# Final combine stage re-pipelined with per-batch result buffers and doubled gate/up PSUM banks; dispatch scatters in the attention stage spaced wider

A Trainium2 kernel in raw Bass, reviewed for correctness before it was run.

## The reference

~~~python
import numpy as np
import jax
import jax.numpy as jnp
def _softmax(x, axis=-1):
    return jax.nn.softmax(x, axis=axis)
def _gelu(x):
    return jax.nn.gelu(x, approximate=True)
def _silu(x):
    return jax.nn.silu(x)
def _sigmoid(x):
    return jax.nn.sigmoid(x)
def _layernorm(x, axis=-1, eps=1e-05):
    m = jnp.mean(x, axis=axis, keepdims=True)
    v = jnp.var(x, axis=axis, keepdims=True)
    return (x - m) / jnp.sqrt(v + eps)
def _scatter_add(tgt, idx, src, axis=0):
    return tgt.at[idx].add(src)
def _segment_sum(src, seg, n):
    return jax.ops.segment_sum(src, seg, n)
kernel_name = 'mk_macaron_d1_jaxref_r8_10a83b'
def setup_inputs(seed: int=0):
    np.random.seed(seed)
    _w = jnp.asarray
    def _L0_attn_setup():
        import jax, jax.numpy as jnp
        import numpy as np
        D_MODEL = 128
        N_HEADS = 16
        HEAD_DIM = D_MODEL // N_HEADS
        MAX_LEN = 256
        BATCH = 2
        SEQ = 256
        key = jax.random.key(seed)
        ks = jax.random.split(key, 10)
        s = 1.0 / np.sqrt(D_MODEL)
        inp = {'x': jax.random.normal(ks[0], (BATCH, SEQ, D_MODEL), dtype=jnp.float32), 'Wq': jax.random.uniform(ks[1], (D_MODEL, D_MODEL), jnp.float32, -s, s), 'bq': jax.random.uniform(ks[2], (D_MODEL,), jnp.float32, -s, s), 'Wk': jax.random.uniform(ks[3], (D_MODEL, D_MODEL), jnp.float32, -s, s), 'bk': jax.random.uniform(ks[4], (D_MODEL,), jnp.float32, -s, s), 'Wv': jax.random.uniform(ks[5], (D_MODEL, D_MODEL), jnp.float32, -s, s), 'bv': jax.random.uniform(ks[6], (D_MODEL,), jnp.float32, -s, s), 'Wo': jax.random.uniform(ks[7], (D_MODEL, D_MODEL), jnp.float32, -s, s), 'bo': jax.random.uniform(ks[8], (D_MODEL,), jnp.float32, -s, s), 'rel_emb': jax.random.normal(ks[9], (MAX_LEN * 2 - 1, HEAD_DIM), dtype=jnp.float32)}
        return inp
    _L0_attn_in = _L0_attn_setup()
    def _L0_ffn_setup():
        import jax, jax.numpy as jnp
        import numpy as np
        LN_EPS = 1e-05
        def _swiglu(h, w_gate_up, w_down):
            gu = h @ w_gate_up.T
            gate, up = jnp.split(gu, 2, axis=-1)
            return jax.nn.silu(gate) * up @ w_down.T
        key = jax.random.key(seed)
        ks = jax.random.split(key, 6)
        d_model, d_ff, E = (128, 512, 8)
        shared_d_ff = d_ff // 4
        routed_d_ff = d_ff - shared_d_ff
        B, S = (4, 256)
        x = jax.random.normal(ks[0], (B, S, d_model), dtype=jnp.float32)
        ln_gamma = jnp.ones((d_model,), jnp.float32)
        ln_beta = jnp.zeros((d_model,), jnp.float32)
        router_w = jax.random.normal(ks[1], (E, d_model), jnp.float32) * 0.02
        gate_up_w = jax.random.normal(ks[2], (E, 2 * routed_d_ff, d_model), jnp.float32) * (1.0 / np.sqrt(d_model))
        down_w = jax.random.normal(ks[3], (E, d_model, routed_d_ff), jnp.float32) * (1.0 / np.sqrt(routed_d_ff))
        shared_gate_up_w = jax.random.normal(ks[4], (2 * shared_d_ff, d_model), jnp.float32) * (1.0 / np.sqrt(d_model))
        shared_down_w = jax.random.normal(ks[5], (d_model, shared_d_ff), jnp.float32) * (1.0 / np.sqrt(shared_d_ff))
        return dict(x=x, ln_gamma=ln_gamma, ln_beta=ln_beta, router_w=router_w, gate_up_w=gate_up_w, down_w=down_w, shared_gate_up_w=shared_gate_up_w, shared_down_w=shared_down_w)
    _L0_ffn_in = _L0_ffn_setup()
    _d = {'L0_attn_x': _L0_attn_in['x'], 'L0_attn_Wq': _L0_attn_in['Wq'], 'L0_attn_bq': _L0_attn_in['bq'], 'L0_attn_Wk': _L0_attn_in['Wk'], 'L0_attn_bk': _L0_attn_in['bk'], 'L0_attn_Wv': _L0_attn_in['Wv'], 'L0_attn_bv': _L0_attn_in['bv'], 'L0_attn_Wo': _L0_attn_in['Wo'], 'L0_attn_bo': _L0_attn_in['bo'], 'L0_attn_rel_emb': _L0_attn_in['rel_emb'], 'L0_ffn_ln_gamma': _L0_ffn_in['ln_gamma'], 'L0_ffn_ln_beta': _L0_ffn_in['ln_beta'], 'L0_ffn_router_w': _L0_ffn_in['router_w'], 'L0_ffn_gate_up_w': _L0_ffn_in['gate_up_w'], 'L0_ffn_down_w': _L0_ffn_in['down_w'], 'L0_ffn_shared_gate_up_w': _L0_ffn_in['shared_gate_up_w'], 'L0_ffn_shared_down_w': _L0_ffn_in['shared_down_w']}
    _x0 = _d['L0_attn_x']
    _d['L0_attn_x'] = jax.random.normal(jax.random.fold_in(jax.random.key(seed), 1), (16, 512, 128), dtype=_x0.dtype)
    del _x0
    return _d
def reference(L0_attn_x, L0_attn_Wq, L0_attn_bq, L0_attn_Wk, L0_attn_bk, L0_attn_Wv, L0_attn_bv, L0_attn_Wo, L0_attn_bo, L0_attn_rel_emb, L0_ffn_ln_gamma, L0_ffn_ln_beta, L0_ffn_router_w, L0_ffn_gate_up_w, L0_ffn_down_w, L0_ffn_shared_gate_up_w, L0_ffn_shared_down_w):
    def _L0_attn_ref(x, Wq, bq, Wk, bk, Wv, bv, Wo, bo, rel_emb):
        import jax, jax.numpy as jnp
        import numpy as np
        D_MODEL = 128
        N_HEADS = 16
        HEAD_DIM = D_MODEL // N_HEADS
        MAX_LEN = 256
        BATCH = 2
        SEQ = 256
        B, L, _ = x.shape
        def lin(x, W, b):
            return jnp.einsum('bld,ed->ble', x, W) + b
        def split_heads(t):
            return t.reshape(B, L, N_HEADS, HEAD_DIM).transpose(0, 2, 1, 3)
        q = split_heads(lin(x, Wq, bq))
        k = split_heads(lin(x, Wk, bk))
        v = split_heads(lin(x, Wv, bv))
        r = jnp.arange(L)
        idx = r[None, :] - r[:, None] + (MAX_LEN - 1)
        rel = rel_emb[idx]
        qk = jnp.einsum('bhld,bhrd->bhlr', q, k) / np.sqrt(HEAD_DIM)
        qk = qk + jnp.einsum('bhld,lrd->bhlr', q, rel)
        att = jax.nn.softmax(qk, axis=-1)
        out = jnp.einsum('bhlr,bhrd->bhld', att, v)
        out = out.transpose(0, 2, 1, 3).reshape(B, L, D_MODEL)
        return lin(out, Wo, bo)
    def _L0_ffn_ref(x, ln_gamma, ln_beta, router_w, gate_up_w, down_w, shared_gate_up_w, shared_down_w):
        import jax, jax.numpy as jnp
        import numpy as np
        LN_EPS = 1e-05
        def _swiglu(h, w_gate_up, w_down):
            gu = h @ w_gate_up.T
            gate, up = jnp.split(gu, 2, axis=-1)
            return jax.nn.silu(gate) * up @ w_down.T
        B, S, D = x.shape
        E = router_w.shape[0]
        top_k = 2
        xt = x.reshape(-1, D)
        mu = jnp.mean(xt, axis=-1, keepdims=True)
        var = jnp.mean(jnp.square(xt - mu), axis=-1, keepdims=True)
        normed = (xt - mu) * jax.lax.rsqrt(var + LN_EPS) * ln_gamma + ln_beta
        logits = normed.astype(jnp.float32) @ router_w.T
        probs = jax.nn.softmax(logits, axis=-1)
        top_v, top_i = jax.lax.top_k(probs, top_k)
        gates = jax.nn.softmax(top_v, axis=-1)
        comb = jnp.sum(jax.nn.one_hot(top_i, E, dtype=gates.dtype) * gates[..., None], axis=1)
        out = jnp.zeros_like(normed)
        for e in range(E):
            y = _swiglu(normed, gate_up_w[e], down_w[e])
            out = out + comb[:, e, None] * y
        out = out + _swiglu(normed, shared_gate_up_w, shared_down_w)
        return out.reshape(B, S, D)
    x = L0_attn_x
    x = x + 0.5 * _L0_ffn_ref(_layernorm(x, axis=-1), L0_ffn_ln_gamma, L0_ffn_ln_beta, L0_ffn_router_w, L0_ffn_gate_up_w, L0_ffn_down_w, L0_ffn_shared_gate_up_w, L0_ffn_shared_down_w)
    x = x + _L0_attn_ref(_layernorm(x, axis=-1), L0_attn_Wq, L0_attn_bq, L0_attn_Wk, L0_attn_bk, L0_attn_Wv, L0_attn_bv, L0_attn_Wo, L0_attn_bo, L0_attn_rel_emb)
    x = x + 0.5 * _L0_ffn_ref(_layernorm(x, axis=-1), L0_ffn_ln_gamma, L0_ffn_ln_beta, L0_ffn_router_w, L0_ffn_gate_up_w, L0_ffn_down_w, L0_ffn_shared_gate_up_w, L0_ffn_shared_down_w)
    return x
_drawn_inputs = setup_inputs
def setup_inputs(seed=0):
    import zlib
    import numpy as np
    out = dict(_drawn_inputs(seed))
    spreads = {'L0_ffn_ln_gamma': (1.0, 0.2), 'L0_ffn_ln_beta': (0.0, 0.1)}
    factors = {'L0_attn_bq': 3.994, 'L0_attn_bk': 8.0}
    for name, (base, spread) in spreads.items():
        noise = np.random.default_rng([zlib.crc32(name.encode()), seed]).standard_normal(out[name].shape)
        drawn = base * np.exp(spread * noise) if base else spread * noise
        out[name] = jnp.asarray(drawn.astype(out[name].dtype))
    for name, factor in factors.items():
        out[name] = (out[name] * factor).astype(out[name].dtype)
    return out
~~~

## The kernel before

This version passed the check below.

Parts that the change does not touch are left out, as marked.

~~~python
from contextlib import ExitStack
import numpy as np
import concourse.bass as bass
from concourse import mybir
F32 = mybir.dt.float32
F32R = mybir.dt.float32r
BF16 = mybir.dt.bfloat16
I32 = mybir.dt.int32
U32 = mybir.dt.uint32
ALU = mybir.AluOpType
ACT = mybir.ActivationFunctionType
AX = mybir.AxisListType.X
P = 128
D = 128
B, L = 16, 512
TOK = B * L
NT = TOK // P
JT = L // P
NB = NT // JT
E, FF, SFF = 8, 384, 128
TOPK = 2
FC = FF // P
TR = 2 * P
REG = TOK + TR
ET = (TOPK * TOK) // TR + E - 1
DX = D + 1
NPAD = (TR // P) * E
SPARE = NPAD + (TR // P) * (ET - (TOPK * TOK) // TR)
EARLY = 4
NA = EARLY * TOPK * 8 * P // TR - E
JP = 2 * JT
H, HD = 16, 8
MAXLEN = 256
LN_EPS = 1e-5
A8 = 8
NQ = L // A8
GT = 16
NG = NQ // GT
RELW = L + NQ - 1
KEYS32 = L // 32
REC = 3 * L
RING = 2
NPAIR = 3
BANKS = 2 * NPAIR
NS = 4
AHEAD = 2
VAT = (5, 9, 13, 17)
XT = 14
XN = 12
NORM = (VAT[-1] - GT) // 2 + 2
NTILE = B * NQ
EARLY_B = 14
NA_B = EARLY_B * TOPK * JT * P // TR - E
AT_O, AT_ADD, AT_STATS, AT_AGGR, AT_ROOT, AT_ROWS, AT_COPY = 28, 38, 38, 40, 50, 48, 52
AT_TURN, AT_LOGITS, AT_TOP, AT_EXP, AT_PICK, AT_RANK, AT_PLACE, AT_SEND = 54, 58, 62, 63, 64, 82, 86, 96
class Sems:
    def __init__(self, nc, ctx, prefix):
        self.nc, self.ctx, self.prefix, self.made = nc, ctx, prefix, {}
    def __call__(self, name):
        if name not in self.made:
            self.made[name] = self.ctx.enter_context(self.nc.semaphore(f"{self.prefix}_{name}"))
# ... lines 62 to 102 left out
def build(nc, T):
    with ExitStack() as top:
        def sb(ctx, name, shape, dt=F32):
            return ctx.enter_context(nc.sbuf_tensor(name, shape, dt))
        def ps(ctx, name, shape):
            return ctx.enter_context(nc.psum_tensor(name, shape, F32))
        def dram(name, shape):
            return nc.dram_tensor(name, shape, F32).ap()
        XR = sb(top, "residual", [P, NT, D])
# ... lines 112 to 121 left out
        K = dict(nc=nc, T=T, sb=sb, ps=ps, XR=XR, ident=ident, mhalf=mhalf, eps=eps, gam=gam, bet=bet, xd=xd, yd=yd,
# ... lines 123 to 141 left out
        K["s_in0"] = top.enter_context(nc.semaphore("qkv_in0"))
        with ExitStack() as c:
            R = gates(K, c, "f1", F32R)
            route(K, "f1", R)
            combine(K, "f1", R)
        with ExitStack() as c:
            R = gates(K, c, "f2", None)
            attention(K, "f2", R)
            finish(K, "f2", R)
def gates(K, c, tag, split):
    nc, sb = K["nc"], K["sb"]
    R = dict(
        DD=sb(c, tag + "_pdiff", [P, NT]),
# ... lines 155 to 162 left out
    R["s_ga"] = [c.enter_context(nc.semaphore(f"{tag}c_loaded{q}")) for q in range(4)]
    R["Y"] = [[K["Os"][TOPK * q + k][:, 0:L].rearrange("p (j d) -> p j d", d=D) for k in range(TOPK)] for q in range(2)]
    return R
def route(K, tag, R):
# ... lines 167 to 172 left out
    NS = TR // P
    XR8, YR = 8, 24
    WCH = E * 2 * FF // NB
    NR = 8
    with ExitStack() as c:
# ... lines 178 to 187 left out
        M = [sb(c, f"{tag}_M{q}", [P, JP, E], BF16) for q in range(2)]
# ... lines 189 to 216 left out
        S = Sems(nc, c, tag)
# ... lines 218 to 228 left out
        SX = Sems(nc, c, xtag)
# ... lines 230 to 233 left out
        KA, KC, KD, KE, KN, KB = 8, JT, 18, 8, 12, 1 + TOPK
        KR = KN + 1
        NW0, NW, NLATE = 4, 10, 11 + 2 * A8
        SC = 16 * TOPK * JT
        PAIRS = NB // 2
# ... lines 239 to 644 left out
        def _(act):
# ... lines 646 to 659 left out
            def normalize(s):
                wait(act, (s_rs, KR * (s // 2 + 1)), (s_sc[s % 4], SC * ((s - NR) // 4 + 1)))
                for j in range(JT):
                    t = JT * s + j
                    nc.scalar.activation(n0[0][s % NR][:, j, 0:D], XR[:, t, :], ACT.Identity, bias=shift[:, t:t + 1],
                                         scale=rs[:, t:t + 1]).then_inc(s_Ca, 1)
            def copy_rows(s):
                act.wait_ge((s_C, s_Ca)[s % 2], KC * (s // 2 + 1))
                nc.scalar.activation(n0[1][s % NR][:, :, 0:D], n0[0][s % NR][:, :, 0:D], ACT.Copy).then_inc(s_nb, 1)
                for k in range(TOPK):
                    nc.scalar.activation(n0[k][s % NR][:, :, D], tid[:, k, tokens(s)], ACT.Copy).then_inc(s_nb, 1)
            def gate(s):
                wait(act, (s_gu, s + 1), (s_h, s - 1))
                nc.scalar.activation(sg[s % 2][:], psG[:], ACT.Silu).then_inc(s_sg, 1)
            normalize(1)
            for p in range(PAIRS):
# ... lines 676 to 712 left out
            for k in range(2):
                weights(Step(0, k, XR8), 0)
            act.wait_ge(s_gu, NB)
            act.wait_ge(s_h, NB)
            def emit(s):
                if s.on(1, ET):
                    xf(s, 1)
                if s.on(0, ET):
                    q = s.slot(0, 2)
                    wait(act, (x_gu, s.n(1)), (x_h, 2 * s.n(-1)))
                    nc.scalar.activation(xsg[q][:, 0:2, :], psGU[q][0], ACT.Silu).then_inc(x_sg, 1)
                    nc.scalar.activation(xsg[q][:, 2, :], psGU[q][1][:, 0, :], ACT.Silu).then_inc(x_sg, 1)
                if s.on(2, ET):
                    weights(s, 2)
# ... lines 727 to 733 left out
        def _(pe):
# ... lines 735 to 740 left out
            def transposes(s):
                wait(pe, ((s_C, s_Ca)[s % 2], KC * (s // 2 + 1)), (s_nT, s - 1))
                for j in range(JT):
                    t = nc.tensor.transpose(psT[s % 2][:, j * P:(j + 1) * P], n0[0][s % NR][:, j, 0:D], ident[:])
                t.then_inc(s_tp, 1)
            def logits(s):
                wait(pe, (s_nT, s + 1), (s_D, KD * (s // 2 - 1) + 2 if s >= 2 else 0))
                for j in range(JT):
                    at = (s % 2 * JT + j) * E
# ... lines 750 to 752 left out
            def gate_up(s):
                wait(pe, (s_sg, s), (s_h, s))
                nc.tensor.matmul(psG[:], sgT[:], nT[s % 2][:], start=True, stop=True)
                nc.tensor.matmul(psU[:], suT[:], nT[s % 2][:], start=True, stop=True).then_inc(s_gu, 1)
            def down(s):
                wait(pe, (s_h, s + 1), (s_add, s))
                for j in range(JT):
                    t = nc.tensor.matmul(psY[:, j, :], h[s % 2][:, j * P:(j + 1) * P], sdT[:], start=True, stop=True)
                t.then_inc(s_dn, 1)
            def ranks(p):
                mk = M[p % 2]
# ... lines 764 to 772 left out
            def tx(s, off):
                q = s.slot(off)
                wait(pe, (s_ld[q], 16 * (s.lap(off) + 1)), (s_xf, s.n(off)))
                if isinstance(s.i, int) and s.n(off) == 0:
                    pe.wait_ge(s_nT, NB)
                for g in range(NS):
                    m = nc.tensor.transpose(psX[:, g, :], Xs[s.slot(off, XR8)][:, g, 0:D], ident[:])
# ... lines 780 to 808 left out
            wait(pe, (s_wd, 16), (s_wl, 1))
            wait(pe, (s_nT, NB), (s_D, KD * PAIRS), (s_E, KE * PAIRS))
            def emit(s):
                if s.on(1, ET):
                    tx(s, 1)
                if s.on(0, ET):
                    q = s.slot(0, 2)
                    if isinstance(s.i, int) and s.n() == 1:
                        wait(pe, (s_sg, NB), (s_h, NB))
                    wait(pe, (s_hl, 3 * s.n(1)))
                    for k in range(FC):
# ... lines 820 to 843 left out
def load_batch(sp, K, b, tiles, sem, which):
    KT, QA, QB, VT = tiles
# ... lines 846 to 867 left out
def combine(K, tag, R):
# ... lines 869 to 872 left out
    with ExitStack() as c:
        Y = R["Y"] + [[sb(c, f"{tag}_Y{q}{k}", [P, JT, D]) for k in range(TOPK)] for q in range(2, 4)]
        S = Sems(nc, c, tag)
# ... lines 876 to 878 left out
        KC, KA = 2 * JT, 2 * JT
# ... lines 880 to 888 left out
        KN = 4
# ... lines 890 to 900 left out
        def _(sp):
            yv = yd[0:TOPK * TOK, :].rearrange("(k n p) d -> p k n d", k=TOPK, p=P)
            def load(s, off):
                q = s.slot(off)
                wait(sp, (s_cb, KC * s.n(off - 3)))
                for k in range(TOPK):
                    sp.dma_start(Y[q][k][:], yv[:, k, bass.ds(JT * s.n(off), JT), :]).then_inc(s_ga[q], 16)
            def emit(s):
                if s.on(2, NB):
                    load(s, 2)
                if s.on(-3, NB):
                    q, b = s.slot(-3), s.n(-3)
                    wait(sp, (s_f, 3 * s.n(-2)), (s_r, s.n(-2)))
                    sp.dma_start(rec[bass.ds(b, 1), :, :].rearrange("a p n -> (a p) n"), rc[q][:]
                                 ).then_inc(s_st[q], 16)
            run_steps(sp, 0, NB - 4, 4, NB - 4, emit)
            for n in range(NB - 4, NB + 3):
                emit(Step(n // 4, n % 4))
                if n < NB:
                    if n == NB - 4:
                        sp.wait_ge(s_st[0], 16)
                    load_batch(sp, K, 0, (K["KT0"], K["QA0"], K["QB0"], K["VT0"]), K["s_in0"], range(n % 4, 21, 4))
            for q in range(4):
                sp.wait_ge(s_st[q], 16 * (NB // 4))
        @block.gpsimd
        def _(pool):
            def emit(s):
                if s.on(-1, NB):
                    q = s.slot(-1)
                    wait(pool, (s_A, KA * s.n()), (s_rs, KN * s.n(-1)))
                    nc.gpsimd.tensor_tensor(ve[:], mv[q][:, :, 1], eps[:], ALU.add).then_inc(s_rs, 1)
                    nc.gpsimd.tensor_scalar(nm[:], mv[q][:, :, 0], -1.0, None, ALU.mult).then_inc(s_rs, 1)
                    wait(pool, (s_rs, KN * s.n(-1) + 2), (s_C, JT * s.n(-4)))
                    nc.gpsimd.tensor_tensor(rs[q][:], ve[:], mhalf[:], ALU.pow).then_inc(s_rs, 1)
                    wait(pool, (s_rs, KN * s.n(-1) + 3))
                    nc.gpsimd.tensor_tensor(sh[q][:], nm[:], rs[q][:], ALU.mult).then_inc(s_rs, 1)
            run_steps(pool, 0, NB + 1, 4, NB, emit)
        @block.vector
        def _(dve):
            def emit(s):
                if s.on(-1, NB):
                    q = s.slot(-1)
                    wait(dve, (s_ga[q], 16 * TOPK * (s.lap(-1) + 1)))
                    for k, gate in ((0, G1), (1, G2)):
                        for j in range(JT):
                            t = JT * s.n(-1) + j
                            x = XR[:, bass.ds(t, 1), :].rearrange("p o d -> p (o d)")
                            nc.vector.scalar_tensor_tensor(out=x, in0=Y[q][k][:, j, :], scalar=gate[:, bass.ds(t, 1)],
                                                           in1=x, op0=ALU.mult, op1=ALU.add).then_inc(s_cb, 1)
                        wait(dve, (s_cb, KC * s.n(-1) + JT * (k + 1)))
                if s.on(-1, NB):
                    wait(dve, (s_A, KA * s.n(-1)))
                if s.on(-1, NB):
                    for j in range(JT):
                        nc.vector.bn_stats(st[:, j, :], flat(XR[:, bass.ds(JT * s.n(-1) + j, 1), :])).then_inc(s_A, 1)
                    wait(dve, (s_A, KA * s.n(-1) + JT))
                if s.on(-1, NB):
                    for j in range(JT):
                        nc.vector.bn_aggr(mv[s.slot(-1)][:, j, :], st[:, j, :]).then_inc(s_A, 1)
                if s.on(-3, NB):
                    q, q2 = s.slot(-3), s.slot(-3, 2)
                    wait(dve, (s_f, 3 * s.n(-2)), (s_st[q], 16 * s.lap(-3)))
                    nc.vector.transpose(rc[q][:, 2 * L:3 * L], Vf[q2][:]).then_inc(s_r, 1)
            for n in range(NB + 3):
                emit(Step(n // 4, n % 4))
        @block.scalar
        def _(act):
            nc.scalar.activation(bks[:], bk[:], ACT.Copy, scale=isq).then_inc(s_bk, 1)
            act.wait_ge(s_bk, 1)
            def emit(s):
                if s.on(-2, NB):
                    q2 = s.slot(-2, 2)
                    wait(act, (s_tp, s.n(-1)), (s_mm, 3 * s.n(-2)))
                    nc.scalar.activation(xT[:], psT[:], ACT.Copy).then_inc(s_xT, 1)
                if s.on(-1, NB):
                    q = s.slot(-1)
                    wait(act, (s_rs, KN * s.n()), (s_tp, s.n(-2)))
                    for j in range(JT):
                        nc.scalar.activation(xn[s.slot(-1, 2)][:, j, :], flat(XR[:, bass.ds(JT * s.n(-1) + j, 1), :]),
                                             ACT.Identity, bias=sh[q][:, j:j + 1], scale=rs[q][:, j:j + 1]).then_inc(s_C, 1)
                if s.on(-2, NB):
                    q = s.slot(-2)
                    wait(act, (s_r, s.n(-3)), (s_st[q], 16 * s.lap(-2)))
                    r = rc[q]
                    for n, (dst, bias, scale) in enumerate(((r[:, 0:L], bq, 1.0), (r[:, L:2 * L], bks, isq),
# ... lines 986 to 991 left out
        def _(pe):
# ... lines 993 to 995 left out
            def emit(s):
                if s.on(-2, NB):
                    wait(pe, (s_C, JT * s.n(-1)), (s_xT, s.n(-2)))
                    for j in range(JT):
                        m = nc.tensor.transpose(psT[:, j * P:(j + 1) * P], xn[s.slot(-2, 2)][:, j, :], ident[:])
                    m.then_inc(s_tp, 1)
                    wait(pe, (s_xT, s.n(-1)), (s_f, 3 * s.n(-2)))
                    for n, w in enumerate((wq, wk, wv)):
                        nc.tensor.matmul(psQ[n][:], w[:], xT[:], start=True, stop=True).then_inc(s_mm, 1)
            keep_busy(36)
            run_steps(pe, 0, NB + 2, 4, NB, emit)
            keep_busy(24)
def attention(K, tag, R2):
    nc, T, sb, ps, rec, ident, gam, bet, xd, yd = (K[k] for k in ("nc", "T", "sb", "ps", "rec", "ident", "gam", "bet", "xd", "yd"))
    with ExitStack() as c:
# ... lines 1011 to 1026 left out
        KT = [b[:, 0:2 * L].rearrange("p (c n) -> p c n", c=2) for b in batch]
        QA, QB = ([b[:, k * L:(k + 2) * L].rearrange("p (c a t) -> p c a t", c=2, a=A8) for b in batch] for k in (2, 4))
        VT = [b[:, 6 * L:] for b in batch]
        SK, SR = ([stats_home[:, (k * NS + s) * P:(k * NS + s + 1) * P].rearrange("p (c h a) -> p c h a", c=2, h=A8)
# ... lines 1031 to 1033 left out
        PT = [home.rearrange("p (r t h a) -> p r t h a", r=KEYS32, t=GT, h=4)
              for home in (weights[:, 16384 // 4:49152 // 4], results[:, 0:32768 // 4])]
        W = [home.rearrange("p (h r k d) -> p h r k d", h=4, r=KEYS32, k=4)
# ... lines 1037 to 1040 left out
        X = [sb(c, f"recip_spread{s}", [P, GT, A8]) for s in range(2)]
        ri = sb(c, "out_recip", [P, 2, GT, A8])
        OT = [sb(c, f"attn_out{s}", [P, A8, NQ]) for s in range(2)]
# ... lines 1044 to 1049 left out
        NR = 3
# ... lines 1051 to 1054 left out
        M = sb(c, tag + "_M", [P, JP, E], BF16)
# ... lines 1056 to 1068 left out
        UP, MAP = 16, 40
        WE = 2 * FF
# ... lines 1071 to 1083 left out
        S = Sems(nc, c, "att")
# ... lines 1085 to 1089 left out
        NIN = 16 * (2 * A8 + 5)
        F = Sems(nc, c, tag + "d")
# ... lines 1092 to 1098 left out
        SX = Sems(nc, c, tag + "x")
# ... lines 1100 to 1103 left out
        KLN, KCR, KD, KE = 4, 1 + TOPK, 17, 5
        SCB = 16 * TOPK * JT
        LASTB, LASTP = B - 1, B // 2 - 1
        def tokens(b):
            return slice(JT * b, JT * b + JT)
        def due(n, at):
            b = n // NQ - 1 - at // NQ
            return b if b >= 0 and n % NQ == at % NQ else None
        def pair_due(n, at):
            b = due(n, at)
            return b // 2 if b is not None and b % 2 else None
# ... lines 1115 to 1124 left out
        def _(sp):
            def load(b):
                q = b % RING
                load_batch(sp, K, b, (KT[q], QA[q], QB[q], VT[q]), s_in[q], range(2 * A8 + 5))
# ... lines 1129 to 1183 left out
            for q in range(4):
                sp.wait_ge(s_st[q], 16 * NG2 * ((ET - q + 3) // 4))
            yv = yd[0:TOPK * TOK, :].rearrange("(k n p) d -> p k n d", k=TOPK, p=P)
            for s in range(2):
                for k in range(TOPK):
                    sp.dma_start(R2["Y"][s][k], yv[:, k, tokens(s), :]).then_inc(R2["s_ga"][s], 16)
        @block.gpsimd
        def _(pool):
# ... lines 1192 to 1194 left out
            mq = maskp[:].unsqueeze(1).broadcast_to([P, GT, A8])
            nc.gpsimd.memset(minus[:], -1.0).then_inc(s_bob, 1)
            pool.wait_ge(s_bob, 1)
            def spread(G):
# ... lines 1199 to 1209 left out
            def add_projected(b):
                wait(pool, (s_oc, b + 1 if b < LASTB else B + 1), (s_bob, b + 2))
                x = XR[:, tokens(b), :]
                tt(x, x, mix[:].rearrange("p (j d) -> p j d", d=D), ALU.add).then_inc(s_xo, 1)
            def root(b):
                ch = Chain(pool, s_ln, KLN * b)
                wait(pool, (s_ag, JT * (b + 1)))
                ch(ts(ve[:], mv[:, tokens(b), 1], 1.0 + LN_EPS, LN_EPS * LN_EPS, ALU.mult, ALU.add))
                ch(ts(nm[:], mv[:, tokens(b), 0], -1.0, 0.0, ALU.mult, ALU.add))
                ch.hold(1)
                ch(tt(rstd[:, tokens(b)], ve[:], mhalf[:], ALU.pow))
                ch.hold()
                ch(tt(shift[:, tokens(b)], nm[:], rstd[:, tokens(b)], ALU.mult))
            def difference(p):
                wait(pool, (s_D, KD * (p + 1)))
                tt(DD[:, pair(p)], v[:, 4, :], v[:, 3, :], ALU.subtract).then_inc(s_dd, 1)
            def send(p, x):
                b, j, k = 2 * p + x // (TOPK * JT), x // TOPK % JT, x % TOPK
                if x % (TOPK * JT) == 0:
                    wait(pool, (s_E, KE * (p + 1)), (s_cr, KCR * (b + 1)), (s_sn[b % 4], SCB * (b // 4)))
                t = JT * b + j
                pool.indirect_dma_start(xd, bass.IndirectOffsetOnAxis(idx[:, k, t:t + 1], 0), n0[k][b % NR][:, j, :], None
                                        ).then_inc(s_sn[b % 4], 16)
            def result(n):
                q, y = n % 4, n % YR
                wait(pool, (s_to, n + 1), (s_y, n + 1), (s_st[q], 16 * NG2 * (n // 4)))
                for g in range(NG2):
                    pool.indirect_dma_start(yd, bass.IndirectOffsetOnAxis(to[y][:, g:g + 1], 0), Ys[y][:, g, :],
                                            None).then_inc(s_st[q], 16)
            def route(n):
                if due(n, AT_ADD) is not None:
                    add_projected(due(n, AT_ADD))
                if due(n, AT_ROOT) is not None:
                    root(due(n, AT_ROOT))
                if pair_due(n, AT_SEND) is not None:
                    difference(pair_due(n, AT_SEND))
                for x in range(TOPK * JP):
                    if pair_due(n, AT_SEND + 2 * x) is not None:
                        send(pair_due(n, AT_SEND + 2 * x), x)
            for b in range(B):
                q = b % RING
                pool.wait_ge(s_in[q], NIN * (b // RING + 1))
                for t in range(0, NQ, 2):
                    n = b * NQ + t
                    u = n // 2
                    if u >= NS:
                        pool.wait_ge(s_sc, 2 * (u - NS) + 2)
                    qk = QA[q][:, :, :, t].unsqueeze(2).broadcast_to([P, 2, A8, A8])
                    tt(SK[u % NS], qk, mk, ALU.mult).then_inc(s_ex, 1)
                    qr = QB[q][:, :, :, t].unsqueeze(3).broadcast_to([P, 2, A8, A8])
                    tt(SR[u % NS], qr, mr, ALU.mult).then_inc(s_ex, 1)
                    G = n // GT - 1
                    if t % GT == XT and G >= 0:
                        spread(G)
                    if t % GT == XN and G >= 1:
                        norm(G - 1)
                    if t == NQ // 2:
                        x = XR[:, tokens(b), :]
                        tt(x, x, bob[:].unsqueeze(1).broadcast_to([P, JT, D]), ALU.add).then_inc(s_bob, 1)
                    route(n)
            spread(B * NG - 1)
            norm(B * NG - 2)
            norm(B * NG - 1)
            add_projected(LASTB)
            result(0)
            root(LASTB)
            for n in range(1, 10):
                result(n)
            difference(LASTP)
            for x in range(TOPK * JP):
                send(LASTP, x)
            for n in range(10, ET):
                result(n)
            for q in range(4):
                pool.wait_ge(s_st[q], 16 * NG2 * ((ET - q + 3) // 4))
        @block.tensor
        def _(pe):
# ... lines 1287 to 1335 left out
            def turn(b, js, out):
                wait(pe, (s_nr, JT * (b + 1)), (s_oc, b + 1 if b < LASTB else B + 1))
                for x, j in enumerate(js):
                    m = nc.tensor.transpose(out[:, x * P:(x + 1) * P], n0[0][b % NR][:, j, 0:D], ident[:])
                m.then_inc(s_tp, 1)
            def logits(b, out):
                wait(pe, (s_nT, b + 1 if b < LASTB else B + 1))
                for j in range(JT):
                    m = nc.tensor.matmul(out[:, j * E:(j + 1) * E], mix[:, j * P:(j + 1) * P], rT[:], start=True, stop=True)
# ... lines 1345 to 1437 left out
        def _(dve):
# ... lines 1439 to 1450 left out
            def stats(b):
                wait(dve, (s_xo, b + 1), (s_ag, JT * b))
                for j in range(JT):
                    nc.vector.bn_stats(st[:, j, :], XR[:, JT * b + j, :]).then_inc(s_bn, 1)
            def aggr(b):
                wait(dve, (s_bn, JT * (b + 1)))
                for j in range(JT):
                    nc.vector.bn_aggr(mv[:, JT * b + j, :], st[:, j, :]).then_inc(s_ag, 1)
            def choose(p, i):
                first, second = s12[:, 0], s12[:, 1]
# ... lines 1461 to 1589 left out
            def split(s, off):
# ... lines 1591 to 1597 left out
                tt(Xl[q][:], Xf[q], Xh[q][:].bitcast(F32), ALU.subtract).then_inc(s_hl, 1)
                wait(dve, (s_ld[s.slot(off)], 16 * (s.lap(off) + 1)), (s_st[s.slot(off)], 16 * NG2 * s.lap(off + 4 - YR)))
                copy(to[t][:], Xs[s.slot(off, XR8)][:, :, D]).then_inc(s_to, 1)
            def tile(s):
                if s.on(-2, ET):
                    wait(dve, (x_dn, s.n(-1)), (s_st[s.slot(-2)], 16 * NG2 * s.lap(2 - YR)))
                    copy(Ys[s.slot(-2, YR)], xY).then_inc(s_y, 1)
                if s.on(1, ET):
# ... lines 1606 to 1628 left out
            for U in range(NTILE // 2):
                for n in (2 * U, 2 * U + 1):
                    dve.wait_ge(s_sc, n + 1)
                    wait(dve, (s_p, n + 1 - BANKS))
                    reduce_max(nmx[U % NPAIR][:, n % 2:n % 2 + 1], psS[U % NPAIR][n % 2][:], AX, negate=True).then_inc(s_mx, 1)
                    small(2 * U, n % 2)
                if U >= 1:
# ... lines 1636 to 1674 left out
        def _(act):
# ... lines 1676 to 1679 left out
            def copy_projected(b, x, cols, of):
                wait(act, (s_op, b + 1 + x), (s_lg, b))
                nc.scalar.activation(mix[:, cols], of, ACT.Copy).then_inc(s_oc, 1)
            def normalize(b, j):
                wait(act, (s_ln, KLN * (b + 1)), (s_sn[(b - NR) % 4], SCB * ((b - NR) // 4 + 1)))
                t = JT * b + j
                nc.scalar.activation(n0[0][b % NR][:, j, 0:D], XR[:, t, :], ACT.Identity, bias=shift[:, t:t + 1],
                                     scale=rstd[:, t:t + 1]).then_inc(s_nr, 1)
            def copy_rows(b):
                wait(act, (s_nr, JT * (b + 1)))
                nc.scalar.activation(n0[1][b % NR][:, :, 0:D], n0[0][b % NR][:, :, 0:D], ACT.Copy).then_inc(s_cr, 1)
                for k in range(TOPK):
                    nc.scalar.activation(n0[k][b % NR][:, :, D], tid[:, k, tokens(b)], ACT.Copy).then_inc(s_cr, 1)
            def turned(b, x, cols, of):
                wait(act, (s_tp, b + 1 + x), (s_xo, b + 1))
                nc.scalar.activation(mix[:, cols], of, ACT.Identity, bias=bet[:], scale=gam[:]).then_inc(s_nT, 1)
            def copy_logits(b, of):
                wait(act, (s_lg, b + 1), (s_D, KD * (b // 2 - 1) + 2))
# ... lines 1698 to 1704 left out
            def xf(s, off):
                wait(act, (s_tx, s.n(off + 1)), (s_hl, 3 * s.n(off - 1)))
                nc.scalar.activation(Xf[s.slot(off, 2)], side[:, 0:TR], ACT.Identity, bias=bet[:], scale=gam[:]).then_inc(s_xf, 1)
            def small(s, off):
                e = expert(act, s, off)
                wait(act, (s_kr, e + 1))
                nc.scalar.activation(Tl[s.slot(off, 2)][:], Wall[:, bass.ds(e * (2 * WE) + WE, WE)], ACT.Copy).then_inc(s_wl, 1)
            def emit(s):
                if s.on(1, ET):
                    xf(s, 1)
                if s.on(0, ET):
                    q = s.slot(0, 2)
                    wait(act, (x_gu, s.n(1)), (x_h, 2 * s.n(-1)))
                    nc.scalar.activation(xsg[q][:, 0:2, :], psGU[q][0], ACT.Silu).then_inc(x_sg, 1)
                    nc.scalar.activation(xsg[q][:, 2, :], psGU[q][1][:, 0, :], ACT.Silu).then_inc(x_sg, 1)
                if s.on(2, ET):
                    small(s, 2)
# ... lines 1722 to 1761 left out
            spread_out(B * NG - 2)
            spread_out(B * NG - 1)
            act.wait_ge(s_sc, NTILE)
            xf(Step(0, 0, XR8), 0)
            act.wait_ge(s_tab, 2)
            act.wait_ge(s_tr, NTILE // 2)
            for k in range(2):
                small(Step(0, k, XR8), 0)
            for n in range(UP):
                emit(Step(n // XR8, n % XR8, XR8))
                if n in (1, 2):
                    copy_projected(LASTB, n - 1, slice((n - 1) * TR, n * TR), spare)
                if n == 6:
                    for j in range(JT):
                        normalize(LASTB, j)
                    copy_rows(LASTB)
                if n in (7, 8):
                    turned(LASTB, n - 7, slice((n - 7) * TR, (n - 6) * TR), spare)
                if n == 9:
                    copy_logits(LASTB, spare)
                if n == 11:
                    exponent(LASTP)
                if n == 14:
                    copy_ranks(LASTP, spare)
            run_steps(act, UP, MAP, UP, MAP, emit, XR8)
            act.wait_ge(s_tab, 4)
            run_steps(act, MAP, ET, MAP, ET // XR8 * XR8, emit, XR8)
            act.wait_ge(s_dd, LASTP + 1)
            nc.scalar.activation(e2[:], DD[:], ACT.Exp).then_inc(s_ez, 1)
def finish(K, tag, R):
    nc, T, sb, ps, XR, ident, gam, bet, yd, rstd, shift = (
        K[k] for k in ("nc", "T", "sb", "ps", "XR", "ident", "gam", "bet", "yd", "rs", "shift"))
    sgT, suT, sdT = (K[k] for k in ("sgT", "suT", "sdT"))
    G1, G2 = R["G1"], R["G2"]
    tag = tag + "c"
    with ExitStack() as c:
        Y = R["Y"] + [[sb(c, f"{tag}_Y{q}{k}", [P, JT, D]) for k in range(TOPK)] for q in range(2, 4)]
        xn = [sb(c, f"{tag}_xn{q}", [P, JT, D]) for q in range(2)]
        nT, sg, h = ([sb(c, f"{tag}_{x}{q}", [P, L]) for q in range(2)] for x in ("nT", "sg", "h"))
        psT = [ps(c, f"{tag}_psT{q}", [P, L]) for q in range(2)]
        psG, psU = (ps(c, f"{tag}_ps{x}", [P, L]) for x in ("gate", "up"))
        psY = [ps(c, f"{tag}_psY{q}", [P, JT, D]) for q in range(2)]
        S = Sems(nc, c, tag)
        s_ga = R["s_ga"]
        s_st = S("stored")
        s_n, s_tp, s_nT, s_gu, s_sg, s_h, s_dn, s_pa, s_cb, s_out = (
            S(x) for x in ("normed", "transp", "nT", "gateup", "silu", "hidden", "down", "second", "first", "shared"))
        block = c.enter_context(nc.Block())
        def tokens(s):
            return slice(JT * s, JT * s + JT)
        @block.sync
        def _(sp):
            yv = yd[0:TOPK * TOK, :].rearrange("(k n p) d -> p k n d", k=TOPK, p=P)
            ov = T["out"].rearrange("(n p) d -> p n d", p=P)
            for s in range(2, NB + 2):
                if s < NB:
                    wait(sp, (s_cb, JT * (s - 3)), (s_pa, 2 * (s - 3)))
                    for k in range(TOPK):
                        sp.dma_start(Y[s % 4][k][:], yv[:, k, tokens(s), :]).then_inc(s_ga[s % 4], 16)
                wait(sp, (s_out, s - 1))
                sp.dma_start(ov[:, tokens(s - 2), :], XR[:, tokens(s - 2), :]).then_inc(s_st, 16)
            sp.wait_ge(s_st, 16 * NB)
        @block.gpsimd
        def _(pool):
            for s in range(NB):
                y, x = Y[s % 4][1][:], XR[:, tokens(s), :]
                wait(pool, (s_ga[s % 4], 16 * TOPK * (s // 4 + 1)))
                nc.gpsimd.tensor_tensor(y, y, G2[:, tokens(s)].unsqueeze(2).broadcast_to([P, JT, D]), ALU.mult).then_inc(s_pa, 1)
                wait(pool, (s_pa, 2 * s + 1), (s_n, JT * (s + 1)))
                nc.gpsimd.tensor_tensor(x, x, y, ALU.add).then_inc(s_pa, 1)
        @block.vector
        def _(dve):
            def gated(s):
                wait(dve, (s_pa, 2 * s + 2))
                for j in range(JT):
                    t = JT * s + j
                    nc.vector.scalar_tensor_tensor(out=XR[:, t, :], in0=Y[s % 4][0][:, j, :], scalar=G1[:, t:t + 1], in1=XR[:, t, :],
                                                   op0=ALU.mult, op1=ALU.add).then_inc(s_cb, 1)
            def hidden(s):
                wait(dve, (s_sg, s + 1), (s_dn, s - 1))
                nc.vector.tensor_tensor(h[s % 2][:], psU[:], sg[s % 2][:], ALU.mult).then_inc(s_h, 1)
            def shared(s):
                wait(dve, (s_dn, s + 1), (s_cb, JT * (s + 1)))
                x = XR[:, tokens(s), :]
                nc.vector.scalar_tensor_tensor(out=x, in0=psY[s % 2][:], scalar=0.5, in1=x, op0=ALU.mult, op1=ALU.add
                                               ).then_inc(s_out, 1)
            for s in range(NB + 2):
                if s >= 2:
                    shared(s - 2)
                if 1 <= s <= NB:
                    hidden(s - 1)
                if s < NB:
                    gated(s)
        @block.scalar
        def _(act):
            def normalize(s):
                wait(act, (s_tp, s - 1))
                for j in range(JT):
                    t = JT * s + j
                    nc.scalar.activation(xn[s % 2][:, j, :], XR[:, t, :], ACT.Identity, bias=shift[:, t:t + 1],
                                         scale=rstd[:, t:t + 1]).then_inc(s_n, 1)
            normalize(0)
            for s in range(NB):
                if s + 1 < NB:
                    normalize(s + 1)
                wait(act, (s_tp, s + 1), (s_gu, s - 1))
                nc.scalar.activation(nT[s % 2][:], psT[s % 2][:], ACT.Identity, bias=bet[:], scale=gam[:]).then_inc(s_nT, 1)
                wait(act, (s_gu, s + 1), (s_h, s - 1))
                nc.scalar.activation(sg[s % 2][:], psG[:], ACT.Silu).then_inc(s_sg, 1)
        @block.tensor
        def _(pe):
            for s in range(NB + 2):
                if s < NB:
                    wait(pe, (s_n, JT * (s + 1)), (s_nT, s - 1))
                    for j in range(JT):
                        m = nc.tensor.transpose(psT[s % 2][:, j * P:(j + 1) * P], xn[s % 2][:, j, :], ident[:])
                    m.then_inc(s_tp, 1)
                if 1 <= s <= NB:
                    b = s - 1
                    wait(pe, (s_nT, b + 1), (s_sg, b), (s_h, b))
                    nc.tensor.matmul(psG[:], sgT[:], nT[b % 2][:], start=True, stop=True)
                    nc.tensor.matmul(psU[:], suT[:], nT[b % 2][:], start=True, stop=True).then_inc(s_gu, 1)
                if s >= 2:
                    b = s - 2
                    wait(pe, (s_h, b + 1), (s_out, b - 1))
                    for j in range(JT):
                        m = nc.tensor.matmul(psY[b % 2][:, j, :], h[b % 2][:, j * P:(j + 1) * P], sdT[:], start=True, stop=True)
                    m.then_inc(s_dn, 1)
_F = np.float32
def kernel(**inputs):
    import concourse.bacc as _bacc
    from concourse.bass_utils import run_bass_kernel_spmd as _run
    a = {k[3:]: np.asarray(v) for k, v in inputs.items()}
    gu, dn = a["ffn_gate_up_w"], a["ffn_down_w"]
    sgu, sdn = a["ffn_shared_gate_up_w"], a["ffn_shared_down_w"]
    rel = a["attn_rel_emb"]
    rel = np.concatenate([rel[MAXLEN - 1:], rel, np.repeat(rel[-1:], L - 1 - (MAXLEN - 1), axis=0)])
    arrays = {
        "x": a["attn_x"].reshape(TOK, D),
        "ident": np.eye(P, dtype=_F),
        "w8": np.broadcast_to(np.arange(E, 0, -1, dtype=_F), (P, E)),
        "maska": np.concatenate([np.kron(np.eye(A8, dtype=_F), np.ones((HD, 1), _F))] * 2),
        "maskp": np.tile(np.eye(A8, dtype=_F), (H, 1)),
        "sumsel": np.einsum("kK,hH,ad->khaHKd", np.eye(4, dtype=_F), np.eye(4, dtype=_F), np.ones((A8, HD), _F)).reshape(P, P),
        "gamma": a["ffn_ln_gamma"].reshape(D, 1),
        "beta": a["ffn_ln_beta"].reshape(D, 1),
        "routerT": a["ffn_router_w"].T,
        "erow": np.broadcast_to(np.arange(E, dtype=_F) * _F(REG), (P, E)),
        "tri": np.triu(np.ones((P, P), _F), 1),
        "ones": np.ones((P, P), _F),
        "tid": np.arange(TOPK * TOK, dtype=_F).reshape(TOPK, NT, P).transpose(2, 0, 1),
        "pads": np.concatenate([np.zeros((SPARE * P, D), _F),
                                np.arange(TOPK * TOK, (TOPK * NT + SPARE) * P, dtype=_F)[:, None]], axis=1),
        "lower": np.broadcast_to(np.tril(np.ones((E, E), _F)), (P, E, E)),
        "tau": np.arange(ET, dtype=_F).reshape(1, ET),
        "shG": sgu[:SFF].T, "shU": sgu[SFF:].T, "shD": sdn.T,
        "WguT": gu.reshape(E * 2 * FF, D).T,
        "WdT": dn.transpose(0, 2, 1).reshape(E * FC, P, D).transpose(1, 0, 2),
        "WqT": a["attn_Wq"].T, "WkT": a["attn_Wk"].T, "WvT": a["attn_Wv"].T,
        "bq": a["attn_bq"].reshape(D, 1), "bk": a["attn_bk"].reshape(D, 1), "bv": a["attn_bv"].reshape(D, 1),
# ... lines 1922 to 1927 left out
    T = {k[3:]: nc.dram_tensor(k, v.shape, U32 if v.dtype == np.uint32 else F32, kind="ExternalInput").ap()
         for k, v in arrays.items()}
    T["out"] = nc.dram_tensor("out", (TOK, D), F32, kind="ExternalOutput").ap()
# ... lines 1931 to 1934 left out
~~~

## The change

The change shortens the tail stage, which adds the two routed expert outputs and the shared expert to the residual. Each batch of four token tiles now has its own pair of result buffers and accumulates into `Y[s][1]`, so the residual `XR` becomes read-only and normalization no longer blocks the additions. Gate and up get two PSUM banks each, `xn` gets three slots, and one of every four normalized tiles moves from the Scalar engine to the Vector engine. In the attention stage the row scatters of each pair are issued every four query steps instead of every two, except for the last early pair, which must finish soon.

~~~diff
--- before.py
+++ after.py
@@ -1243,10 +1243,12 @@
                     root(due(n, AT_ROOT))
                 if pair_due(n, AT_SEND) is not None:
                     difference(pair_due(n, AT_SEND))
                 for x in range(TOPK * JP):
-                    if pair_due(n, AT_SEND + 2 * x) is not None:
-                        send(pair_due(n, AT_SEND + 2 * x), x)
+                    for apart in (2, 4):
+                        p = pair_due(n, AT_SEND + apart * x)
+                        if p is not None and apart == (2 if p == EARLY_B // 2 - 1 else 4):
+                            send(p, x)
             for b in range(B):
                 q = b % RING
                 pool.wait_ge(s_in[q], NIN * (b // RING + 1))
                 for t in range(0, NQ, 2):
@@ -1794,96 +1796,115 @@
     sgT, suT, sdT = (K[k] for k in ("sgT", "suT", "sdT"))
     G1, G2 = R["G1"], R["G2"]
     tag = tag + "c"
     with ExitStack() as c:
-        Y = R["Y"] + [[sb(c, f"{tag}_Y{q}{k}", [P, JT, D]) for k in range(TOPK)] for q in range(2, 4)]
-        xn = [sb(c, f"{tag}_xn{q}", [P, JT, D]) for q in range(2)]
+        Y = R["Y"] + [[sb(c, f"{tag}_Y{q}{k}", [P, JT, D]) for k in range(TOPK)] for q in range(2, NB)]
+        xn = [sb(c, f"{tag}_xn{q}", [P, JT, D]) for q in range(3)]
         nT, sg, h = ([sb(c, f"{tag}_{x}{q}", [P, L]) for q in range(2)] for x in ("nT", "sg", "h"))
-        psT = [ps(c, f"{tag}_psT{q}", [P, L]) for q in range(2)]
-        psG, psU = (ps(c, f"{tag}_ps{x}", [P, L]) for x in ("gate", "up"))
+        psT, psG, psU = ([ps(c, f"{tag}_ps{x}{q}", [P, L]) for q in range(2)] for x in ("T", "gate", "up"))
         psY = [ps(c, f"{tag}_psY{q}", [P, JT, D]) for q in range(2)]
         S = Sems(nc, c, tag)
         s_ga = R["s_ga"]
         s_st = S("stored")
-        s_n, s_tp, s_nT, s_gu, s_sg, s_h, s_dn, s_pa, s_cb, s_out = (
-            S(x) for x in ("normed", "transp", "nT", "gateup", "silu", "hidden", "down", "second", "first", "shared"))
+        s_n, s_nv, s_tp, s_nT, s_gu, s_sg, s_h, s_dn, s_pa, s_cb, s_out = (
+            S(x) for x in ("normed", "normed_dve", "transp", "nT", "gateup", "silu", "hidden", "down", "second", "first", "shared"))
         block = c.enter_context(nc.Block())
+        JA = JT - 1
         def tokens(s):
             return slice(JT * s, JT * s + JT)
         @block.sync
         def _(sp):
             yv = yd[0:TOPK * TOK, :].rearrange("(k n p) d -> p k n d", k=TOPK, p=P)
             ov = T["out"].rearrange("(n p) d -> p n d", p=P)
-            for s in range(2, NB + 2):
-                if s < NB:
-                    wait(sp, (s_cb, JT * (s - 3)), (s_pa, 2 * (s - 3)))
-                    for k in range(TOPK):
-                        sp.dma_start(Y[s % 4][k][:], yv[:, k, tokens(s), :]).then_inc(s_ga[s % 4], 16)
-                wait(sp, (s_out, s - 1))
-                sp.dma_start(ov[:, tokens(s - 2), :], XR[:, tokens(s - 2), :]).then_inc(s_st, 16)
+            def load(s):
+                for k in reversed(range(TOPK)):
+                    sp.dma_start(Y[s][k][:], yv[:, k, tokens(s), :]).then_inc(s_ga[s % 4], 16)
+            for s in range(2, 5):
+                wait(sp, (s_cb, JT * (s - 3)))
+                load(s)
+            for s in range(NB):
+                if s + 5 < NB:
+                    wait(sp, (s_cb, JT * (s + 2)))
+                    load(s + 5)
+                wait(sp, (s_out, s + 1))
+                sp.dma_start(ov[:, tokens(s), :], Y[s][1][:]).then_inc(s_st, 16)
             sp.wait_ge(s_st, 16 * NB)
         @block.gpsimd
         def _(pool):
             for s in range(NB):
-                y, x = Y[s % 4][1][:], XR[:, tokens(s), :]
+                y = Y[s][1][:]
                 wait(pool, (s_ga[s % 4], 16 * TOPK * (s // 4 + 1)))
                 nc.gpsimd.tensor_tensor(y, y, G2[:, tokens(s)].unsqueeze(2).broadcast_to([P, JT, D]), ALU.mult).then_inc(s_pa, 1)
-                wait(pool, (s_pa, 2 * s + 1), (s_n, JT * (s + 1)))
-                nc.gpsimd.tensor_tensor(x, x, y, ALU.add).then_inc(s_pa, 1)
+                wait(pool, (s_pa, 2 * s + 1))
+                nc.gpsimd.tensor_tensor(y, y, XR[:, tokens(s), :], ALU.add).then_inc(s_pa, 1)
         @block.vector
         def _(dve):
+            def normalize(s):
+                t = JT * s + JA
+                wait(dve, (s_tp, s - 2))
+                nc.vector.tensor_scalar(xn[s % 3][:, JA, :], XR[:, t, :], rstd[:, t:t + 1], shift[:, t:t + 1], ALU.mult, ALU.add
+                                        ).then_inc(s_nv, 1)
             def gated(s):
-                wait(dve, (s_pa, 2 * s + 2))
+                wait(dve, (s_ga[s % 4], 16 * TOPK * (s // 4 + 1)), (s_pa, 2 * s + 2))
                 for j in range(JT):
                     t = JT * s + j
-                    nc.vector.scalar_tensor_tensor(out=XR[:, t, :], in0=Y[s % 4][0][:, j, :], scalar=G1[:, t:t + 1], in1=XR[:, t, :],
-                                                   op0=ALU.mult, op1=ALU.add).then_inc(s_cb, 1)
+                    nc.vector.scalar_tensor_tensor(out=Y[s][1][:, j, :], in0=Y[s][0][:, j, :], scalar=G1[:, t:t + 1],
+                                                   in1=Y[s][1][:, j, :], op0=ALU.mult, op1=ALU.add).then_inc(s_cb, 1)
             def hidden(s):
-                wait(dve, (s_sg, s + 1), (s_dn, s - 1))
-                nc.vector.tensor_tensor(h[s % 2][:], psU[:], sg[s % 2][:], ALU.mult).then_inc(s_h, 1)
+                wait(dve, (s_sg, s + 1), (s_gu, s + 1), (s_dn, s - 1))
+                nc.vector.tensor_tensor(h[s % 2][:], psU[s % 2][:], sg[s % 2][:], ALU.mult).then_inc(s_h, 1)
             def shared(s):
                 wait(dve, (s_dn, s + 1), (s_cb, JT * (s + 1)))
-                x = XR[:, tokens(s), :]
+                x = Y[s][1][:]
                 nc.vector.scalar_tensor_tensor(out=x, in0=psY[s % 2][:], scalar=0.5, in1=x, op0=ALU.mult, op1=ALU.add
                                                ).then_inc(s_out, 1)
-            for s in range(NB + 2):
-                if s >= 2:
-                    shared(s - 2)
-                if 1 <= s <= NB:
-                    hidden(s - 1)
+            for s in range(2):
+                normalize(s)
+            for s in range(NB + 1):
+                if s + 2 < NB:
+                    normalize(s + 2)
                 if s < NB:
+                    hidden(s)
                     gated(s)
+                if s >= 1:
+                    shared(s - 1)
         @block.scalar
         def _(act):
             def normalize(s):
-                wait(act, (s_tp, s - 1))
-                for j in range(JT):
+                wait(act, (s_tp, s - 2))
+                for j in range(JA):
                     t = JT * s + j
-                    nc.scalar.activation(xn[s % 2][:, j, :], XR[:, t, :], ACT.Identity, bias=shift[:, t:t + 1],
+                    nc.scalar.activation(xn[s % 3][:, j, :], XR[:, t, :], ACT.Identity, bias=shift[:, t:t + 1],
                                          scale=rstd[:, t:t + 1]).then_inc(s_n, 1)
-            normalize(0)
-            for s in range(NB):
-                if s + 1 < NB:
-                    normalize(s + 1)
-                wait(act, (s_tp, s + 1), (s_gu, s - 1))
-                nc.scalar.activation(nT[s % 2][:], psT[s % 2][:], ACT.Identity, bias=bet[:], scale=gam[:]).then_inc(s_nT, 1)
-                wait(act, (s_gu, s + 1), (s_h, s - 1))
-                nc.scalar.activation(sg[s % 2][:], psG[:], ACT.Silu).then_inc(s_sg, 1)
+            for s in range(2):
+                normalize(s)
+            for s in range(NB + 1):
+                if s < NB:
+                    wait(act, (s_tp, s + 1), (s_gu, s - 1))
+                    nc.scalar.activation(nT[s % 2][:], psT[s % 2][:], ACT.Identity, bias=bet[:], scale=gam[:]).then_inc(s_nT, 1)
+                if s >= 1:
+                    b = s - 1
+                    wait(act, (s_gu, b + 1), (s_h, b - 1))
+                    nc.scalar.activation(sg[b % 2][:], psG[b % 2][:], ACT.Silu).then_inc(s_sg, 1)
+                if s + 2 < NB:
+                    normalize(s + 2)
         @block.tensor
         def _(pe):
-            for s in range(NB + 2):
+            def transposes(s):
+                wait(pe, (s_n, JA * (s + 1)), (s_nv, s + 1), (s_nT, s - 1))
+                for j in range(JT):
+                    m = nc.tensor.transpose(psT[s % 2][:, j * P:(j + 1) * P], xn[s % 3][:, j, :], ident[:])
+                m.then_inc(s_tp, 1)
+            transposes(0)
+            for s in range(NB + 1):
+                if s + 1 < NB:
+                    transposes(s + 1)
                 if s < NB:
-                    wait(pe, (s_n, JT * (s + 1)), (s_nT, s - 1))
-                    for j in range(JT):
-                        m = nc.tensor.transpose(psT[s % 2][:, j * P:(j + 1) * P], xn[s % 2][:, j, :], ident[:])
-                    m.then_inc(s_tp, 1)
-                if 1 <= s <= NB:
+                    wait(pe, (s_nT, s + 1), (s_sg, s - 1), (s_h, s - 1))
+                    nc.tensor.matmul(psG[s % 2][:], sgT[:], nT[s % 2][:], start=True, stop=True)
+                    nc.tensor.matmul(psU[s % 2][:], suT[:], nT[s % 2][:], start=True, stop=True).then_inc(s_gu, 1)
+                if s >= 1:
                     b = s - 1
-                    wait(pe, (s_nT, b + 1), (s_sg, b), (s_h, b))
-                    nc.tensor.matmul(psG[:], sgT[:], nT[b % 2][:], start=True, stop=True)
-                    nc.tensor.matmul(psU[:], suT[:], nT[b % 2][:], start=True, stop=True).then_inc(s_gu, 1)
-                if s >= 2:
-                    b = s - 2
                     wait(pe, (s_h, b + 1), (s_out, b - 1))
                     for j in range(JT):
                         m = nc.tensor.matmul(psY[b % 2][:, j, :], h[b % 2][:, j * P:(j + 1) * P], sdT[:], start=True, stop=True)
                     m.then_inc(s_dn, 1)
~~~

## The check

The check is the build for the chip, then a run in the instruction-level simulator with its race detector on. The run must end, and the outputs must be finite and agree with the reference within bounds. The ways it can end:

A. it passes
B. a data race: two accesses to the same memory (SBUF, PSUM or DRAM) that nothing orders, a PSUM bank conflict among them
C. a semaphore race: a wait that different increments can meet, or an increment or clear that is not ordered with a wait and can change what the wait sees
D. deadlock or hang: instructions wait on each other for ever, whether the build finds the cycle, the simulator stops, or the run times out
E. NaN or inf turns up in an output or on the way
F. wrong values: finite, but they differ from the reference by more than the check allows
G. a read of memory that was never written or still holds another tile's data, or an access out of bounds
H. the build refuses the kernel: no space, an operand or instruction that the hardware rules do not allow, or a check of the builder such as low-precision accumulation
I. the chip stops the program with an error

## The review, before the run

**Scatter schedule.** `NQ` is 64 and `AT_SEND` is 96.
- With spacing 4, x = 0..7 gives 96..124, so pair p sends batch 2p in block 2p+3 at t = 32..60. x = 8..15 gives 128..156, so batch 2p+1 goes out in block 2p+4 at t = 0..28.
- All these t are even, as `range(0, NQ, 2)` needs. Pair 5 ends in block 14.
- Pair 6 keeps spacing 2 and finishes in block 15 at t = 62. Pair 7 is still sent after the loop.
- At x = 0 both spacings name the same step, but the `apart ==` test lets only one through, so nothing is sent twice.

**`n0` reuse (`NR = 3`).** `normalize(b)` on the Scalar engine waits for the sends of b-3. It also waits for `root(b)`, which Pool issues in block b+1 at t = 50. The sends of b-3 come in block b at the latest, earlier in Pool's program. The later sends therefore cannot form a cycle. The `s_sn[b % 4]` waits and counts are unchanged.

**Loads and `s_ga`.** Load n waits for `s_cb >= 4(n-3)`, meaning `gated(n-4)` is done. Both waiters on the shared semaphore (Pool and `gated`) have then passed. Each batch adds 32, and the waits are 32, 64, 96 and 128. Batches 0 and 1 still come from the attention block. The loops `range(2, 5)` and `s + 5 < NB` cover 2..15 once each.

**`Y[s][1]`.** The chain is load (`s_ga`), Pool multiply, Pool add (`s_pa` 2s+1), `gated` (`s_pa` 2s+2), `shared` (`s_cb` 4(s+1)), store (`s_out` s+1). Every link is an explicit wait. No slot is reused, so a store in flight meets no later write. `Y[s][0]` now has a direct `s_ga` wait on DVE. `XR` has no writer left in this stage.

**`xn`.** ACT writes j = 0..2 and DVE writes j = 3, which are disjoint. Slot s%3 is rewritten after `s_tp >= s-2`, so transposes(s-3) is done. PE waits for `s_n >= 3(s+1)` and `s_nv >= s+1`.

**PSUM.** The four pairs `psT`, `psG`, `psU` and `psY`, at 2 KiB each, take exactly eight banks.
- `psT[s%2]` is rewritten after `s_nT >= s-1`.
- `psG` and `psU` are rewritten after `s_sg >= s-1` and `s_h >= s-1`.
- `psY` is rewritten after `s_out >= b-1`.
- Each is the correct distance of two, so two engines never share a bank at once.

**`nT`, `sg`, `h`.** They are guarded by `s_gu >= s-1`, `s_h >= b-1` and `s_dn >= s-1`, also a distance of two.

**Deadlock.**
- PE runs T(s+1), GU(s), down(s-1). DVE runs N(s+2), hidden(s), gated(s), shared(s-1). ACT runs nT(s), Silu(s-1), N(s+2).
- T(s+1) needs DVE's N(s+1), which follows shared(s-3) in DVE's trip s-2 and so needs down(s-3) from PE's trip s-2.
- down(s-1) needs hidden(s-1), which needs Silu(s-1) in ACT's trip s, after nT(s) and GU(s-1). All are earlier or independent.
- SP's trip s waits for `gated(s+1)`, whose load is already issued.
- The last trip, s = 16, runs Silu(15), down(15) and shared(15). The final `s_st` count is 256, matching 16 stores.

**Numerics and operands.** `tensor_scalar` with mult then add by `rstd` and `shift` equals the ACT affine up to rounding. It feeds only the shared expert, not the routing. In-place `scalar_tensor_tensor` existed before. `Y[0]` and `Y[1]` were already fp32 DMA targets, so storing from them involves no cast.

**Least trust: SBUF space.** The stage grows from about 24 KiB to 56 + 6 + 12 = 74 KiB per partition, beside top-level tensors that are partly not shown. The Trainium skill's SBUF page gives roughly 208 KiB usable. Attention's own tensors are released first. The visible permanent ones (32 KiB residual, the `Os` homes, one preloaded batch, small constants) plausibly leave enough. The eight banks likewise assume no permanent PSUM tensor, and none is visible.

Chances: A 0.88, B 0.025, C 0.015, D 0.015, E 0.005, F 0.01, G 0.01, H 0.035, I 0.005.

Forecast: A.

## The result

The version passed the check. It also gave the right result on a Trainium2 chip.

## Which parts matter

Each of these was run through the same check:

- the change without its part at lines 1816 to 1822 (from `for s in range(2, NB + 2):`) of the kernel before: read memory that it had not written, or went out of bounds ("RuntimeError: Attempt to read data for sbuf tensor f2c_Y41 (id: 255) accessed memory that's potentially conflicting with /   - arena_weights (line 106, ")

## Why

**Loads and result buffers.** Each batch s in 0..15 has its own `Y[s][0]` and `Y[s][1]`. Batches 0 and 1 are filled at the end of the attention block. `range(2, 5)` fills 2 to 4, and `if s + 5 < NB:` with `load(s + 5)` fills 5 to 15, once each. The load target must follow the buffer list, and the run with a part left out shows this.

With the old sync loop kept, the loads still go to `Y[s % 4][k]`, so batch 4 lands in `Y[0]`. Its two DMAs still raise `s_ga[0]` to 64, which is the count Pool needs for s = 4: `16 * TOPK * (4 // 4 + 1)`. Pool's multiply is the first reader of `Y[4][1]`, and nothing has written it. The tensor named in the error, `f2c_Y41`, has q = 4 and k = 1. The semaphore counts were right and the address was not. The message also places that tensor over the bytes of `arena_weights`.

**Shared load semaphores.** `s_ga[s % 4]` still serves every fourth batch. Load n waits for `s_cb >= 4(n - 3)`, which is reached when `gated(n - 4)` has finished. By then Pool and `gated`, the two waiters on that semaphore, have passed their waits for batch n-4. Without this wait, increments of two loads could mix on one count (not run).

**The chain on `Y[s][1]`.** Five links order it:
- Pool multiplies after `s_ga`.
- Pool adds `XR` after `wait(pool, (s_pa, 2 * s + 1))`.
- `gated` follows `(s_pa, 2 * s + 2)`.
- `shared` follows `(s_cb, JT * (s + 1))`.
- The store follows `(s_out, s + 1)`.

No batch buffer is used twice for different data in this stage, so a store in flight meets no later write. `XR` is only read here, which is why Pool's old wait on `s_n` could go. Keeping the accumulation in `XR` while dropping that wait would have raced with both `normalize` functions (not run).

**Normalized tiles.** `xn` is written by two engines in disjoint parts: j = 0..2 by Scalar, j = 3 by Vector. The transposes wait for `(s_n, JA * (s + 1)), (s_nv, s + 1)`, one count per writer. Slot s % 3 is rewritten only after `s_tp >= s - 2`, when transposes(s-3) are done. Two slots would need a stronger wait at the start: Vector's `normalize(2)` follows no wait on transposes(0), so it could overwrite the tile they read (not run).

**PSUM.** `psT`, `psG`, `psU` and `psY`, two each, use eight banks, and each is rewritten only when its reader two batches back has finished. For gate and up the waits are `(s_sg, s - 1), (s_h, s - 1)`. The build and the race detector accepted this.

**Order of the engines.** PE's trip s runs T(s+1), GU(s), down(s-1). T(s+1) needs Vector's N(s+1), from Vector's trip s-1. The `shared(s-3)` before it needs, of PE's work, down(s-3), from PE's trip s-2. The run ended.

**Scatters.** With spacing 4, x = 8..15 fall in block 2p+4. For pair 6 that would be block 16, which does not exist, so eight sends would be lost (not run). The test `apart == (2 if p == EARLY_B // 2 - 1 else 4)` keeps pair 6 at spacing 2, and its last send is in block 15 at t = 62.

**Not settled.** The scatter change was not run alone. The tightness of the semaphore distances was not tested by removing them. The readers of the early scatters lie partly in lines left out.

## On a chip

The version gave the right result on a Trainium2 chip, so the pass carried over in the run shown. The Trainium skill's page "DMA: Bandwidth & Descriptors" says that two DMAs in flight on one semaphore can fill a wait before the earlier data has landed, and here the `s_cb` wait before each load from batch 4 on keeps successive batches on `s_ga` apart. How the speed changed is shown by nothing here.

## The review in hindsight

The forecast was right. The deciding step was following each batch from load to store: "`range(2, 5)` and `s + 5 < NB` cover 2..15 once each", joined to "Every link is an explicit wait. No slot is reused". The run without the new sync loop fails where that coverage is first missing, at batch 4.

The place given least trust, SBUF space, was settled by the build. The estimate of 74 KiB for the stage follows from the shapes, and the error text of the part run shows one new buffer lying over `arena_weights`, a tensor whose allocation is not printed, which agrees with the released space the review counted on.

The counts on `xn`, PSUM and the engine order agree with the pass. The review computed where pair 6 ends but did not say that spacing 4 would have pushed half its sends past the last block; that left the reason for the special case unstated, without affecting the answer.

## What to carry to other kernels

When a ring of buffers becomes one buffer per batch while the semaphores stay a ring, check the two indices separately. A load into the old ring slot still raises the semaphore its reader waits on, so that wait is met while the reader's address was never written. List which load writes each buffer, first to last, and then check that the wait before each load still separates the batches that share a semaphore.
